# A change to a kernel

A Trainium2 kernel in Tile for eight cores. Each change is traced through the code before it is run; then its result is given, and at the end why.

## The inputs

From the reference program:

~~~python
kernel_name = 'mk_decoder_preln_d1_seqx_r4_c11409'
~~~

The reference program's inputs, by name, type and shape, before any split over the cores:

~~~text
x: bfloat16 [8, 256, 256]
ctx_768: bfloat16 [8, 256, 192]
L0_attn_W_qkvb: bfloat16 [256, 3088]
L0_attn_W_o: bfloat16 [1024, 256]
L0_attn_ln_g: bfloat16 [256]
L0_attn_ln_b: bfloat16 [256]
L0_xattn_Wq: bfloat16 [256, 1024]
L0_xattn_Wk: bfloat16 [192, 1024]
L0_xattn_Wv: bfloat16 [192, 1024]
L0_xattn_Wout: bfloat16 [1024, 256]
L0_xattn_bout: bfloat16 [256]
L0_ffn_router_w: bfloat16 [256, 8]
L0_ffn_w1: bfloat16 [8, 256, 1024]
L0_ffn_w2: bfloat16 [8, 1024, 256]
~~~

## The kernel

This version passes the check below.

~~~python
import numpy as np
from concourse import mybir
import concourse.bass as bass
BF = mybir.dt.bfloat16
F32 = mybir.dt.float32
U32 = mybir.dt.uint32
AF = mybir.ActivationFunctionType
OP = mybir.AluOpType
AX = mybir.AxisListType
MESH = ("core_a", "core_b", "hbm")
GROUPS = [list(range(8))]
def input_shard_spec():
    return {
        "L0_xattn_Wq": (None, MESH),
        "L0_xattn_Wk": (None, MESH),
        "L0_xattn_Wv": (None, MESH),
        "L0_ffn_w1": (MESH, None, None),
        "L0_ffn_w2": (MESH, None, None),
    }
def _consts():
    import ml_dtypes
    p = np.arange(128)
    t, b = p // 16, p % 16
    same_b = b[:, None] == b[None, :]
    strict = same_b & (t[:, None] < t[None, :])
    incl = same_b & (t[:, None] <= t[None, :])
    same_t = t[:, None] == t[None, :]
    l1 = same_t & (b[:, None] < b[None, :])
    u = t[:, None] < t[None, :]
    blk = np.zeros((128, 2))
    blk[:64, 0] = 1
    blk[64:, 1] = 1
    iota = np.broadcast_to(np.arange(1, 257), (128, 256))
    cb = np.concatenate([np.eye(128), -1.0 * strict, incl, blk, l1, u, same_t, np.ones((128, 128)), iota], axis=1)
    cf = np.concatenate([
        np.eye(128), np.ones((128, 128)),
        np.broadcast_to(np.arange(8), (128, 8)),
        1 + p[:, None] + 128 * np.arange(16)[None, :],
        np.broadcast_to(256.0 * np.arange(8) + 1, (128, 8)),
    ], axis=1)
    spread = np.zeros((8, 4, 2, 64))
    for h in range(8):
        spread[h, h // 2, h % 2] = 1
    own = np.zeros((8, 128, 256), np.float32)
    for c in range(8):
        m = np.zeros((2, 8, 8))
        m[:, :, c] = 1
        own[c, :, :128] = m.reshape(1, 128)
        m = np.zeros((2, 8, 8))
        m[:, c, :] = 1
        own[c, :, 128:] = m.reshape(1, 128)
    return (cb.astype(ml_dtypes.bfloat16), cf.astype(np.float32), own, spread.reshape(8, 512).astype(ml_dtypes.bfloat16))
def kernel(tc, ins, outs):
    nc = tc.nc
    out = outs[0]
    EPS = 1e-5
    GAP_LN = 9
    LAG = 2
    SM = 1.5 / float(np.sqrt(128.0))
    KN2 = (60.0 / (16.0 * SM)) ** 2
    cb_np, cf_np, own_np, cs_np = _consts()
    cb_d = nc.inline_tensor(cb_np)
    cf_d = nc.inline_tensor(cf_np)
    own_d = nc.inline_tensor(own_np)
    cs_d = nc.inline_tensor(cs_np)
    pid_a = nc.sync.partition_id()
    import contextlib
    import itertools
    with contextlib.ExitStack() as es:
        P = lambda name, bufs=1: es.enter_context(tc.sbuf_pool(name=name, bufs=bufs))
        wp = P("weights")
        st = P("state")
        tmp = P("tmp", 2)
        tmp3 = P("tmp3", 4)
        tmp1 = P("tmp1", 1)
        psS = es.enter_context(tc.psum_pool(name="psS", bufs=3))
        psO = es.enter_context(tc.psum_pool(name="psO", bufs=3))
        psM = es.enter_context(tc.psum_pool(name="psM", bufs=2))
        cur = {"p": "s"}
        def M(name, dt=F32, n=512, tag=None):
            tag = tag or cur["p"]
            pool = {"s": psS, "o": psO, "m": psM}[tag]
            return pool.tile([128, n], dt, name=name, tag=tag)
        zero = wp.tile([128, 512], BF, name="zero")
        nc.vector.memset(zero[:], 0.0)
        ones1 = wp.tile([1, 512], BF, name="ones1")
        nc.vector.memset(ones1[:], 1.0)
        neg1 = wp.tile([128, 1], F32, name="neg1")
        nc.vector.memset(neg1[:], -1.0)
        xt = [st.tile([128, 256], BF, name=f"xt{g}") for g in range(2)]
        def load_x(g):
            src = ins["x"][:, 128 * g:128 * g + 128, :].rearrange("t (b r) d -> t b r d", r=8)
            nc.sync.dma_start(out=xt[g][:], in_=src[:, :, bass.ds(pid_a, 1), :].rearrange("t b o d -> t (b o) d"))
        load_x(0)
        idt = wp.tile([128, 128], BF, name="idt")
        nc.scalar.dma_start(out=idt[:], in_=cb_d[:, 0:128])
        wqkv = [wp.tile([128, 2, 1544], BF, name=f"wqkv{hf}") for hf in range(2)]
        wsrc = ins["L0_attn_W_qkvb"].rearrange("(k p) n -> p k n", p=128)
        cm = wp.tile([128, 258], BF, name="cm")
        ctx = wp.tile([128, 16, 192], BF, name="ctx")
        csrc = ins["ctx_768"].rearrange("b s c -> (b s) c").rearrange("(p j) c -> p j c", j=16)
        for hf in range(2):
            for k in range(2):
                nc.sync.dma_start(out=wqkv[hf][:, k, :], in_=wsrc[:, k, 1544 * hf:1544 * hf + 1544])
            if hf == 0:
                nc.sync.dma_start(out=cm[:], in_=cb_d[:, 128:386])
        nc.sync.dma_start(out=ctx[:], in_=csrc)
        load_x(1)
        cb = wp.tile([128, 768], BF, name="cb")
        nc.sync.dma_start(out=cb[:], in_=cb_d[:, 386:1154])
        cf = wp.tile([128, 288], F32, name="cf")
        nc.sync.dma_start(out=cf[:], in_=cf_d[:, :])
        spread = wp.tile([8, 512], BF, name="spread")
        nc.sync.dma_start(out=spread[:], in_=cs_d[:, :])
        vecs = wp.tile([128, 3, 256], BF, name="vecs")
        for i, nme in enumerate(("L0_attn_ln_g", "L0_attn_ln_b", "L0_xattn_bout")):
            nc.sync.dma_start(out=vecs[:, i], in_=ins[nme].rearrange("(o n) -> o n", o=1).to_broadcast([128, 256]))
        wkv = wp.tile([96, 2, 2, 128], BF, name="wkv")
        for i, nme in enumerate(("L0_xattn_Wk", "L0_xattn_Wv")):
            nc.sync.dma_start(out=wkv[:, :, i], in_=ins[nme].rearrange("(k p) n -> p k n", p=96))
        wo = wp.tile([128, 8, 256], BF, name="wo")
        nc.sync.dma_start(out=wo[:], in_=ins["L0_attn_W_o"].rearrange("(k p) n -> p k n", p=128))
        wq = wp.tile([128, 2, 128], BF, name="wq")
        nc.sync.dma_start(out=wq[:], in_=ins["L0_xattn_Wq"].rearrange("(k p) n -> p k n", p=128))
        wout = wp.tile([128, 8, 256], BF, name="wout")
        nc.sync.dma_start(out=wout[:], in_=ins["L0_xattn_Wout"].rearrange("(k p) n -> p k n", p=128))
        rw = wp.tile([128, 2, 8], BF, name="rw")
        nc.sync.dma_start(out=rw[:], in_=ins["L0_ffn_router_w"].rearrange("(k p) n -> p k n", p=128))
        w1 = wp.tile([128, 2, 1024], BF, name="w1")
        nc.sync.dma_start(out=w1[:], in_=ins["L0_ffn_w1"][0].rearrange("(k p) n -> p k n", p=128))
        w2 = wp.tile([128, 8, 256], BF, name="w2")
        nc.sync.dma_start(out=w2[:], in_=ins["L0_ffn_w2"][0].rearrange("(k p) n -> p k n", p=128))
        own = wp.tile([128, 256], F32, name="own")
        nc.sync.dma_start(out=own[:], in_=own_d[bass.ds(pid_a, 1)].rearrange("o p n -> (o p) n"))
        rwc = wp.tile([128, 2, 8], F32, name="rwc")
        ident = idt[:]
        maskT = cm[:, 0:256]
        blk2 = cm[:, 256:258]
        L1m, Um, STm = cb[:, 0:128], cb[:, 128:256], cb[:, 256:384]
        ones_b = cb[:, 384:512]
        iota = cb[:, 512:768]
        identf = cf[:, 0:128]
        ones_f = cf[:, 128:256]
        iota8 = cf[:, 256:264]
        slotid = cf[:, 264:280]
        mh = wp.tile([128, 1], F32, name="mh")
        nc.gpsimd.memset(mh[:], -0.5)
        mhalf = mh[:]
        def center_router():
            pc = M("prw", tag="o")
            for k in range(2):
                nc.tensor.matmul(pc[:, 0:8], lhsT=ones_b, rhs=rw[:, k, :], start=(k == 0), stop=(k == 1))
            mn = wp.tile([128, 8], F32, name="rwmean")
            nc.vector.tensor_scalar(mn[:], pc[:, 0:8], 1.0 / 256, None, OP.mult)
            nc.vector.tensor_tensor(rwc[:], rw[:], mn[:].unsqueeze(1).to_broadcast([128, 2, 8]), OP.subtract)
        def rstd_of(src, nm):
            s6 = tmp.tile([128, 6], F32, name=f"s6{nm}", tag=f"s6{nm[-1]}")
            nc.vector.bn_stats(s6[:], src)
            mv = tmp.tile([128, 2], F32, name=f"mv{nm}", tag=f"mv{nm[-1]}")
            nc.vector.bn_aggr(mv[:], s6[:])
            ve = tmp.tile([128, 1], F32, name=f"ve{nm}", tag=f"ve{nm[-1]}")
            nc.vector.tensor_scalar(ve[:], mv[:, 1:2], EPS, None, OP.add)
            rs = tmp.tile([128, 1], F32, name=f"rs{nm}", tag=f"rs{nm[-1]}")
            nc.gpsimd.tensor_tensor(rs[:], ve[:], mhalf, OP.pow)
            return mv[:, 0:1], rs[:]
        h32 = [st.tile([128, 256], F32, name=f"h32{g}") for g in range(2)]
        hT = [st.tile([128, 2, 128], BF, name=f"hT{g}") for g in range(2)]
        phi = [[st.tile([128, 8, 128], BF, name=f"phi{g}{hf}") for hf in range(2)] for g in range(2)]
        Y = [[st.tile([128, 512], BF, name=f"Y{g}{hf}") for hf in range(2)] for g in range(2)]
        AT = [st.tile([128, 16, 256], BF, name=f"AT{g}", tag=f"AT{g}") for g in range(2)]
        gam = [[st.tile([128, 8], F32, name=f"gam{g}{hf}") for hf in range(2)] for g in range(2)]
        rmB = [[st.tile([128, 512], BF, name=f"rmB{g}{hf}") for hf in range(2)] for g in range(2)]
        x1 = [st.tile([128, 256], F32, name=f"x1{g}") for g in range(2)]
        x1nT = [st.tile([128, 2, 128], BF, name=f"x1nT{g}") for g in range(2)]
        xall = [st.tile([128, 8, 2, 128], BF, name=f"xall{g}") for g in range(2)]
        w4 = [wqkv[hf][:].rearrange("p k (h c) -> p k h c", c=193) for hf in range(2)]
        wqk = [wp.tile([128, 2, 2, 512], BF, name=f"wqk{hf}") for hf in range(2)]
        def run(gen):
            for _ in gen:
                pass
        def wqk_copy(hf, k, kq, eng):
            off = 64 - 64 * kq
            eng(wqk[hf][:, k, kq, :].rearrange("p (h c) -> p h c", c=64), w4[hf][:, k, :, off:off + 64])
        def transpose_to(dst, src_bf, nm):
            pt = M(f"pt{nm}", BF, 1024)
            for k in range(2):
                nc.tensor.transpose(pt[:, 128 * k:128 * k + 128], src_bf[:, 128 * k:128 * k + 128], ident)
            return nc.vector.tensor_copy(dst[:].rearrange("p k n -> p (k n)"), pt[:, :256])
        def fw_ln(g):
            s6 = tmp.tile([128, 6], F32, name=f"s6a{g}", tag=f"s6{g}")
            nc.vector.bn_stats(s6[:], xt[g][:])
            yield
            mv = tmp.tile([128, 2], F32, name=f"mva{g}", tag=f"mv{g}")
            nc.vector.bn_aggr(mv[:], s6[:])
            yield
            ve = tmp.tile([128, 1], F32, name=f"vea{g}", tag=f"ve{g}")
            nc.vector.tensor_scalar(ve[:], mv[:, 1:2], EPS, None, OP.add)
            rs = tmp.tile([128, 1], F32, name=f"rsa{g}", tag=f"rs{g}")
            nc.gpsimd.tensor_tensor(rs[:], ve[:], mhalf, OP.pow)
            yield
            hb = tmp1.tile([128, 256], BF, name=f"hb{g}", tag=f"hb{g}")
            nc.vector.tensor_scalar(hb[:], xt[g][:], mv[:, 0:1], rs[:], OP.subtract, OP.mult)
            nc.gpsimd.tensor_scalar(h32[g][:], xt[g][:], mv[:, 0:1], rs[:], OP.subtract, OP.mult)
            yield
            transpose_to(hT[g], hb, f"h{g}")
        def fw_front(g, hf, kqs=(0, 1)):
            for kq in kqs:
                pk = M(f"pk{g}{hf}{kq}")
                nc.tensor.matmul(pk[:], lhsT=ones1[:, 0:128], rhs=ones1[:], start=True, stop=True, skip_group_check=True)
                if g == 0:
                    yield
                for jj in range(4):
                    for k in range(2):
                        nc.tensor.matmul(pk[:, 128 * jj:128 * jj + 128], lhsT=wqk[hf][:, k, kq, 128 * jj:128 * jj + 128], rhs=hT[g][:, k, :], start=False, stop=True, skip_group_check=True)
                e1 = tmp.tile([128, 512], F32, name=f"e1{g}{hf}{kq}", tag=f"e1{g}")
                nc.scalar.activation(e1[:], pk[:], AF.Exp, bias=neg1[:])
                yield
                if True:
                    nc.vector.scalar_tensor_tensor(phi[g][hf][:, 4 * kq:4 * kq + 4, :].rearrange("p b n -> p (b n)"), e1[:], 1.0, pk[:], OP.min, OP.max)
                yield
        def fw_beta(g, hf):
            sb = M(f"sb{g}{hf}")
            for k in range(2):
                nc.tensor.matmul(sb[:, 0:8], lhsT=hT[g][:, k, :], rhs=w4[hf][:, k, :, 192], start=(k == 0), stop=(k == 1))
            be = tmp.tile([128, 8], F32, name=f"be{g}{hf}", tag=f"be{g}")
            nc.scalar.activation(be[:], sb[:, 0:8], AF.Tanh, scale=0.5)
            yield
            sm = M(f"sm{g}{hf}")
            for j in range(8):
                nc.tensor.matmul(sm[:, 2 * j:2 + 2 * j], lhsT=phi[g][hf][:, j, :], rhs=blk2, start=True, stop=True)
            nk = tmp.tile([128, 16], F32, name=f"nk{g}{hf}", tag=f"nk{g}")
            nc.vector.tensor_copy(nk[:], sm[:, 0:16])
            rr = rrs[g, hf] = tmp.tile([128, 16], F32, name=f"rr{g}{hf}", tag=f"rr{g}")
            nc.vector.reciprocal(rr[:], nk[:])
            if g == 0 and hf == 1:
                yield
            nc.vector.scalar_tensor_tensor(be[:], be[:], 1.0, rr[:, 0:8], OP.add, OP.mult)
            nc.vector.scalar_tensor_tensor(gam[g][hf][:], be[:], 0.5, rr[:, 0:8], OP.mult, OP.mult)
            nks[g, hf] = nk
        def fw_v(g, hf):
            pv = M(f"pv{g}{hf}")
            for k in range(2):
                nc.tensor.matmul(pv[:], lhsT=hT[g][:, k, :], rhs=w4[hf][:, k, :, 128:192], start=(k == 0), stop=(k == 1))
            yield
            nc.vector.tensor_tensor(Y[g][hf][:].rearrange("p (h d) -> p h d", d=64), pv[:].rearrange("p (h d) -> p h d", d=64),
                                    nks[g, hf][:, 0:8].unsqueeze(2).to_broadcast([128, 8, 64]), OP.mult)
        nks = {}
        apool = {}
        rrs = {}
        def fw_gram(g, hf):
            for jj in range(2):
                yield
                pg = [M(f"pg{g}{hf}{jj}{r}", tag=("m" if g else None)) for r in range(2)]
                for q in range(2):
                    j = 2 * jj + q
                    for r in range(2):
                        ph = phi[g][hf][64 * r:64 * r + 64]
                        nc.tensor.matmul(pg[r][:, 256 * q:256 * q + 256].rearrange("p (a n) -> p a n", a=2), lhsT=ph[:, j, :],
                                         rhs=ph.rearrange("p (a j) n -> p a j n", a=2)[:, :, j, :], start=True, stop=True)
                for r in range(2):
                    for q in range(2):
                        hh = 2 * (2 * jj + q) + r
                        h = 8 * hf + hh
                        if r == 1 and hf + jj + q < 3:
                            raw = tmp.tile([128, 256], BF, name=f"raw{g}{h}", tag=f"raw{g}")
                            nc.scalar.activation(raw[:], pg[r][:, 256 * q:256 * q + 256], AF.Copy, scale=gam[g][hf][:, hh:hh + 1])
                            apool[g] = nc.gpsimd.tensor_tensor(AT[g][:, h, :], raw[:], maskT, OP.mult)
                        else:
                            nc.vector.scalar_tensor_tensor(AT[g][:, h, :], pg[r][:, 256 * q:256 * q + 256], gam[g][hf][:, hh:hh + 1], maskT, OP.mult, OP.mult)
        def fw_scale(g, hf, rr):
            run(fw_scale2(g, hf, rr))
        def fw_scale2(g, hf, rr):
            pr = M(f"pr{g}{hf}")
            nc.tensor.transpose(pr[:8, 0:128], rr[:, 8:16], identf)
            rT = tmp1.tile([8, 128], BF, name=f"rT{g}{hf}", tag=f"rT{g}{hf}")
            nc.vector.tensor_scalar(rT[:], pr[:8, 0:128], 0.125, None, OP.mult)
            yield
            yield
            pb = M(f"pb{g}{hf}")
            for j in range(4):
                nc.tensor.matmul(pb[:, 128 * j:128 * j + 128], lhsT=spread[:, 128 * j:128 * j + 128], rhs=rT[:], start=True, stop=True)
            nc.scalar.copy(rmB[g][hf][:], pb[:])
        def fw_iter(g, f, it, nch):
            w = 1024 // nch
            fn = [tmp.tile([128, w], BF, name=f"f{g}{it}{c}", tag=f"f{g}{c}") for c in range(nch)]
            pfs = []
            for c in range(nch):
                pf = M(f"pf{g}{it}{c}", tag="so"[c % 2])
                pfs.append(pf)
                yv = Y[g][c * w // 512][:, (c * w) % 512:(c * w) % 512 + w]
                onact = c % 2
                if onact:
                    nc.tensor.matmul(pf[:, :w], lhsT=ident, rhs=yv, start=True, stop=True, skip_group_check=True)
                for hh in range(w // 64):
                    h = c * (w // 64) + hh
                    mm = nc.tensor.matmul(pf[:, 64 * hh:64 * hh + 64], lhsT=AT[g][:, h, 0:128], rhs=f[c][:, 64 * hh:64 * hh + 64],
                                     start=not onact, stop=True, skip_group_check=True)
                if onact:
                    nc.scalar.copy(fn[c][:], pf[:, :w])
                else:
                    nc.vector.tensor_tensor(fn[c][:], yv, pf[:, :w], OP.add)
            return fn, mm
        def fw_back(g, f, nch):
            w = 1024 // nch
            oT = tmp1.tile([128, 8, 128], BF, name=f"oT{g}", tag=f"oT{g}")
            for c in range(2):
                yield
                po = M(f"po{g}{c}")
                for jj in range(4):
                    for r in range(2):
                        h = 2 * (4 * c + jj) + r
                        o0 = 64 * h % w
                        nc.tensor.matmul(po[64 * r:64 * r + 64, 128 * jj:128 * jj + 128], lhsT=f[64 * h // w][:, o0:o0 + 64], rhs=AT[g][:, h, 128:256], start=True, stop=True, skip_group_check=True)
                nc.vector.tensor_tensor(oT[:, 4 * c:4 * c + 4].rearrange("p a b -> p (a b)"), po[:], rmB[g][c][:], OP.mult)
            for _ in range(2):
                yield
            pa = M(f"pa{g}")
            for j in range(8):
                nc.tensor.matmul(pa[:, :256], lhsT=oT[:, j, :], rhs=wo[:, j, :], start=(j == 0), stop=(j == 7))
            y = tmp1.tile([128, 256], F32, name=f"y{g}", tag=f"y{g}")
            nc.vector.tensor_tensor(y[:], h32[g][:], pa[:, :256], OP.add)
            mu, rs = rstd_of(y[:], f"b{g}")
            u = tmp1.tile([128, 256], F32, name=f"u{g}", tag=f"u{g}")
            nc.vector.scalar_tensor_tensor(u[:], y[:], mu, vecs[:, 0], OP.subtract, OP.mult)
            xb = tmp1.tile([128, 256], F32, name=f"xb{g}", tag=f"xb{g}")
            with tc.issue_after(apool[0].ins):
                nc.gpsimd.tensor_tensor(xb[:], xt[g][:], vecs[:, 1], OP.add)
            nc.vector.scalar_tensor_tensor(x1[g][:], u[:], rs, xb[:], OP.mult, OP.add)
            mu, rs = rstd_of(x1[g][:], f"c{g}")
            xn = tmp1.tile([128, 256], BF, name=f"xn{g}", tag=f"xn{g}")
            nc.vector.tensor_scalar(xn[:], x1[g][:], mu, rs, OP.subtract, OP.mult)
            for _ in range(GAP_LN):
                yield
            transpose_to(x1nT[g], xn, f"x{g}")
            with tc.collective(replica_groups=GROUPS, shared_outs=[xall[g][:]], sems=1) as cc:
                n = cc.remote_dma_broadcast_einops(xall[g][:], x1nT[g][:], remote_sem=cc.sems[0], repeat="R p k n -> S p R k n")
                cc.wait_inc(cc.sems[0], n, acquire=[xall[g][:]])
        ctxT = [st.tile([128, 2048], BF, name=f"ctxT{k}", tag=f"ctxT{k}") for k in range(2)]
        KT = st.tile([128, 2048], BF, name="KT")
        V = st.tile([128, 16, 129], BF, name="V")
        nc.gpsimd.memset(V[:, :, 128:129], 1.0)
        def ctx_t():
            for jj in range(4):
                for k in range(2):
                    pt = M(f"pc{jj}{k}", BF, 1024)
                    for q in range(4):
                        nc.tensor.transpose(pt[:96, 128 * q:128 * q + 128], ctx[:, 4 * jj + q, 96 * k:96 * k + 96], ident)
                    nc.scalar.copy(ctxT[k][:96, 512 * jj:512 * jj + 512], pt[:96, :512])
                    yield
        def kproj():
            for c in range(4):
                pk = M(f"pkk{c}", tag="m")
                for k in range(2):
                    nc.tensor.matmul(pk[:], lhsT=wkv[:, k, 0], rhs=ctxT[k][:96, 512 * c:512 * c + 512], start=(k == 0), stop=(k == 1))
                nc.scalar.copy(KT[:, 512 * c:512 * c + 512], pk[:])
                yield
        def vproj():
            for c in range(4):
                pk = M(f"pvv{c}", tag="o")
                for q in range(4):
                    j = 4 * c + q
                    for k in range(2):
                        nc.tensor.matmul(pk[:, 128 * q:128 * q + 128], lhsT=ctxT[k][:96, 128 * j:128 * j + 128], rhs=wkv[:, k, 1], start=(k == 0), stop=(k == 1))
                nc.scalar.copy(V[:, 4 * c:4 * c + 4, 0:128], pk[:].rearrange("p (a b) -> p a b", a=4))
                yield
        sno = [st.tile([128, 16], BF, name=f"sno{g}") for g in range(2)]
        reo = [st.tile([128, 8, 16], BF, name=f"reo{g}") for g in range(2)]
        for g in range(2):
            nc.gpsimd.memset(sno[g][:], 0.0)
        def guard():
            pm = M("pgm", tag="m")
            for k in range(2):
                nc.tensor.matmul(pm[:, :128], lhsT=wq[:, k, :], rhs=wq[:, k, :], start=(k == 0), stop=(k == 1))
            gm = tmp1.tile([128, 128], BF, name="gm", tag="gm")
            nc.scalar.copy(gm[:], pm[:, :128])
            kks = []
            for c in range(4):
                yield
                pk = M(f"pgk{c}", tag="m")
                nc.tensor.matmul(pk[:], lhsT=gm[:], rhs=KT[:, 512 * c:512 * c + 512], start=True, stop=True)
                kk = tmp1.tile([128, 512], BF, name=f"kk{c}", tag=f"kk{c}")
                nc.vector.tensor_tensor(kk[:], pk[:], KT[:, 512 * c:512 * c + 512], OP.mult)
                kks.append(kk)
            yield
            pn = M("pgn", tag="m")
            for c in range(4):
                for q in range(4):
                    nc.tensor.matmul(pn[:, 4 * c + q:4 * c + q + 1], lhsT=kks[c][:, 128 * q:128 * q + 128], rhs=ones_b[:, 0:1], start=True, stop=True, skip_group_check=True)
            km = tmp1.tile([128, 1], F32, name="km", tag="km")
            nc.vector.reduce_max(km[:], pn[:, 0:16], axis=AX.X)
            fl = tmp1.tile([128, 1], BF, name="fl", tag="fl")
            nc.vector.tensor_scalar(fl[:], km[:], KN2, None, OP.is_ge)
            yield
            pz = M("pgz", tag="m")
            nc.tensor.matmul(pz[:, 0:1], lhsT=ones_b, rhs=fl[:], start=True, stop=True)
            for g in range(2):
                nc.vector.tensor_scalar(sno[g][:, 8:9], pz[:, 0:1], 0.5, None, OP.is_ge)
        aT = [st.tile([128, 8, 128], BF, name=f"aT{g}") for g in range(2)]
        aR = [st.tile([128, 8, 128], BF, name=f"aR{g}") for g in range(2)]
        def qproj(g):
            qT = tmp1.tile([128, 2, 512], BF, name=f"qT{g}", tag=f"qT{g}")
            for c in range(2):
                pq = M(f"pq{g}{c}")
                for k in range(2):
                    nc.tensor.matmul(pq[:].rearrange("p (r n) -> p r n", r=4), lhsT=wq[:, k, :], rhs=xall[g][:, 4 * c:4 * c + 4, k, :], start=(k == 0), stop=(k == 1))
                nc.scalar.copy(qT[:, c], pq[:])
            return qT
        lastpr = [None]
        def attn(g, qT):
            po = [M(f"po{g}{b}", tag="o") for b in range(3)]
            for b in range(3):
                nc.tensor.matmul(po[b][:, 0:387], lhsT=zero[:, 0:128], rhs=zero[:, 0:387], start=True, stop=True, skip_group_check=True)
            prs = {}
            def scores(n):
                j, c = n // 2, n % 2
                pS = M(f"pS{g}{j}{c}", tag="s")
                nc.tensor.matmul(pS[:], lhsT=KT[:, 128 * j:128 * j + 128], rhs=qT[:, c, :], start=True, stop=True)
                prs[n] = lastpr[0] = tmp3.tile([128, 512], BF, name=f"pr{g}{j}{c}", tag="pr")
                nc.scalar.activation(prs[n][:], pS[:], AF.Exp, scale=SM)
            for n in range(LAG):
                scores(n)
            for n in range(32):
                if n + LAG < 32:
                    scores(n + LAG)
                j, c = n // 2, n % 2
                for rr in range(4):
                    r = 4 * c + rr
                    nc.tensor.matmul(po[r // 3][:, 129 * (r % 3):129 * (r % 3) + 129], lhsT=prs[n][:, 128 * rr:128 * rr + 128], rhs=V[:, j, :], start=False, stop=True, skip_group_check=True)
                yield
            rl = tmp.tile([128, 8], F32, name=f"rl{g}", tag=f"rl{g}")
            for b in range(3):
                nr = 3 if b < 2 else 2
                pv = po[b][:, 0:129 * nr].rearrange("p (r n) -> p r n", n=129)
                nc.vector.reciprocal(rl[:, 3 * b:3 * b + nr], pv[:, :, 128])
                if b == 2:
                    for r in range(6, 8):
                        nc.scalar.activation(aT[g][:, r, :], pv[:, r - 6, 0:128], AF.Copy, scale=rl[:, r:r + 1])
                    continue
                nc.vector.tensor_tensor(aT[g][:, 3 * b:3 * b + nr, :], pv[:, :, 0:128], rl[:, 3 * b:3 * b + nr].unsqueeze(2).to_broadcast([128, nr, 128]), OP.mult)
            exchange(g)
        def exchange(g):
            with tc.collective(replica_groups=GROUPS, shared_outs=[aR[g][:]], sems=1) as cc:
                n = cc.remote_dma_broadcast_einops(aR[g][:], aT[g][:], remote_sem=cc.sems[0], rearrange="R p S n -> S p R n")
                cc.wait_inc(cc.sems[0], n, acquire=[aR[g][:]])
        def attn_max(g):
            cur["p"] = "s"
            qT = tmp1.tile([128, 2, 512], BF, name=f"qT{g}", tag=f"qT{g}")
            for c in range(2):
                pq = M(f"fq{g}{c}")
                for k in range(2):
                    nc.tensor.matmul(pq[:].rearrange("p (r n) -> p r n", r=4), lhsT=wq[:, k, :], rhs=xall[g][:, 4 * c:4 * c + 4, k, :], start=(k == 0), stop=(k == 1))
                nc.vector.tensor_copy(qT[:, c], pq[:])
            for r in range(8):
                q = qT[:, r // 4, 128 * (r % 4):128 * (r % 4) + 128]
                m4 = tmp.tile([128, 4], F32, name=f"m4{g}{r}", tag="m4")
                for c in range(4):
                    pS = M(f"fS{g}{r}{c}")
                    nc.tensor.matmul(pS[:], lhsT=q, rhs=KT[:, 512 * c:512 * c + 512], start=True, stop=True)
                    nc.vector.reduce_max(m4[:, c:c + 1], pS[:], axis=AX.X)
                nb = tmp.tile([128, 1], F32, name=f"nb{g}{r}", tag="nb")
                nc.vector.reduce_max(nb[:], m4[:], axis=AX.X)
                nc.vector.tensor_scalar(nb[:], nb[:], -SM, None, OP.mult)
                po = M(f"fo{g}{r}", tag="o")
                for c in range(4):
                    pS = M(f"fT{g}{r}{c}")
                    nc.tensor.matmul(pS[:], lhsT=q, rhs=KT[:, 512 * c:512 * c + 512], start=True, stop=True)
                    pr = tmp3.tile([128, 512], BF, name=f"fp{g}{r}{c}", tag="pr")
                    nc.scalar.activation(pr[:], pS[:], AF.Exp, bias=nb[:], scale=SM)
                    pt = M(f"ft{g}{r}{c}", BF, 1024, tag="m")
                    for b in range(4):
                        nc.tensor.transpose(pt[:, 128 * b:128 * b + 128], pr[:, 128 * b:128 * b + 128], ident)
                    pT = tmp3.tile([128, 512], BF, name=f"fU{g}{r}{c}", tag="pr")
                    nc.vector.tensor_copy(pT[:], pt[:, 0:512])
                    for b in range(4):
                        nc.tensor.matmul(po[:, 0:129], lhsT=pT[:, 128 * b:128 * b + 128], rhs=V[:, 4 * c + b, :], start=(c + b == 0), stop=(c + b == 6))
                rl = tmp.tile([128, 1], F32, name=f"fl{g}{r}", tag="frl")
                nc.vector.reciprocal(rl[:], po[:, 128:129])
                nc.vector.tensor_scalar(aT[g][:, r, :], po[:, 0:128], rl[:], None, OP.mult)
            exchange(g)
        x2 = [st.tile([128, 256], F32, name=f"x2{g}") for g in range(2)]
        gate = [st.tile([128, 1], F32, name=f"gate{g}") for g in range(2)]
        snx = [st.tile([128, 256], BF, name=f"snx{g}") for g in range(2)]
        rex = {}
        fi = [st.tile([128, 1], F32, name=f"fi{g}") for g in range(2)]
        def warm(n, rhs, name, tag="m"):
            pw = M(name, tag=tag)
            for _ in range(n):
                nc.tensor.matmul(pw[:], lhsT=zero[:, 0:128], rhs=rhs, start=True, stop=True)
        def post(g):
            rex[g] = st.tile([128, 8, 256], BF, name=f"rex{g}", tag=f"rex{g}")
            xb = tmp1.tile([128, 256], F32, name=f"xc{g}", tag=f"xb{g}")
            nc.gpsimd.tensor_tensor(xb[:], x1[g][:], vecs[:, 2], OP.add)
            aX = tmp1.tile([128, 8, 128], BF, name=f"aX{g}", tag=f"oT{g}")
            for hf in range(2):
                paT = M(f"paT{g}{hf}", BF, 1024)
                for h in range(4):
                    nc.tensor.transpose(paT[:, 128 * h:128 * h + 128], aR[g][:, 4 * hf + h, :], ident)
                (nc.scalar.copy if hf else nc.vector.tensor_copy)(aX[:, 4 * hf:4 * hf + 4].rearrange("p a b -> p (a b)"), paT[:, 0:512])
            yield
            yield
            px = M(f"px{g}")
            for h in range(8):
                nc.tensor.matmul(px[:, :256], lhsT=aX[:, h, :], rhs=wout[:, h, :], start=(h == 0), stop=(h == 7))
            nc.vector.tensor_tensor(x2[g][:], xb[:], px[:, :256], OP.add)
            yield
            yield
            pt = M(f"ptf{g}")
            xT = tmp1.tile([128, 256], F32, name=f"xT{g}", tag=f"xT{g}")
            for k in range(2):
                nc.tensor.transpose(pt[:, 128 * k:128 * k + 128], x2[g][:, 128 * k:128 * k + 128], identf)
            nc.scalar.copy(xT[:], pt[:, :256])
            yield
            pL = M(f"pL{g}")
            for k in range(2):
                nc.tensor.matmul(pL[:, 0:8], lhsT=xT[:, 128 * k:128 * k + 128], rhs=rwc[:, k, :], start=(k == 0), stop=(k == 1))
            mu, rs = rstd_of(x2[g][:], f"d{g}")
            m8 = tmp.tile([128, 8], F32, name=f"m8{g}", tag=f"m8{g}")
            nc.vector.max(m8[:], pL[:, 0:8])
            i8 = tmp.tile([128, 8], U32, name=f"i8{g}", tag=f"i8{g}")
            nc.vector.max_index(i8[:], m8[:], pL[:, 0:8])
            nc.vector.tensor_copy(fi[g][:], i8[:, 0:1])
            nc.vector.tensor_scalar(sno[g][:, 0:8], iota8, fi[g][:], None, OP.is_equal)
            nc.vector.tensor_scalar(snx[g][:], x2[g][:], mu, rs, OP.subtract, OP.mult)
            with tc.collective(replica_groups=GROUPS, shared_outs=[reo[g][:], rex[g][:]], sems=2) as cc:
                n0 = cc.remote_dma_broadcast_einops(reo[g][:], sno[g][:], remote_sem=cc.sems[0], repeat="R p n -> S p R n")
                n1 = cc.remote_dma_broadcast_einops(rex[g][:], snx[g][:], remote_sem=cc.sems[1], repeat="R p n -> S p R n")
                cc.wait_inc(cc.sems[0], n0, acquire=[reo[g][:]])
                cc.wait_inc(cc.sems[1], n1, acquire=[rex[g][:]])
            nm = tmp.tile([128, 1], F32, name=f"nm{g}", tag=f"nm{g}")
            nc.vector.tensor_scalar(nm[:], m8[:, 0:1], -1.0, rs, OP.mult, OP.mult)
            ex = tmp.tile([128, 8], F32, name=f"ex{g}", tag=f"ex{g}")
            se = tmp.tile([128, 1], F32, name=f"se{g}", tag=f"se{g}")
            nc.scalar.activation(ex[:], pL[:, 0:8], AF.Exp, bias=nm[:], scale=rs, accum_out=se[:])
            nc.vector.reciprocal(gate[g][:], se[:])
            if g == 1:
                gd = tmp.tile([128, 8], F32, name="gd", tag=f"gd{g}")
                nc.scalar.activation(gd[:], ex[:], AF.Gelu_apprx_tanh)
        def moe(load_flag):
            OH = [reo[g][:, :, 0:8] for g in range(2)]
            tot = [tmp1.tile([128, 8], BF, name=f"tot{g}", tag=f"tot{g}") for g in range(2)]
            t1 = tmp1.tile([128, 128], F32, name="t1", tag="t1")
            oo = tmp1.tile([128, 128], F32, name="oo", tag="oo")
            pp = M("pp")
            pg = [pp[:, 64 * g:64 * g + 64].rearrange("p (r e) -> p r e", e=8) for g in range(2)]
            pa = pp[:, 0:128].rearrange("p (i e) -> p i e", e=8)
            v3 = lambda tl, g: tl[:, 64 * g:64 * g + 64].rearrange("p (r e) -> p r e", e=8)
            kw = dict(stop=True, skip_group_check=True)
            for g in range(2):
                with nc.allow_low_precision("small integer counts are exact in bf16"):
                    nc.vector.reduce_sum(tot[g][:], OH[g].rearrange("p r e -> p e r"), axis=AX.X)
                if g == 0:
                    nc.tensor.matmul(pa, lhsT=Um, rhs=tot[0][:].unsqueeze(1).to_broadcast([128, 16, 8]), start=True, **kw)
                    nc.tensor.matmul(pg[1], lhsT=STm, rhs=tot[0][:].unsqueeze(1).to_broadcast([128, 8, 8]), start=False, **kw)
                if g == 1 and load_flag:
                    warm(9, zero[:], "warm3")
                for r in range(7):
                    nc.tensor.matmul(pg[g][:, r + 1:, :], lhsT=ident, rhs=OH[g][:, r:r + 1, :].to_broadcast([128, 7 - r, 8]), start=False, **kw)
                nc.tensor.matmul(pg[g], lhsT=L1m, rhs=tot[g][:].unsqueeze(1).to_broadcast([128, 8, 8]), start=False, **kw)
                if g == 1:
                    nc.tensor.matmul(pa, lhsT=Um, rhs=tot[1][:].unsqueeze(1).to_broadcast([128, 16, 8]), start=False, **kw)
                nc.vector.tensor_tensor(v3(t1, g), OH[g], v3(own, g), OP.mult)
                nc.gpsimd.tensor_tensor(v3(oo, g), OH[g], v3(own[:, 128:256], g), OP.mult)
            pos = tmp1.tile([128, 128], F32, name="pos", tag="pos")
            nc.scalar.copy(pos[:], pp[:, 0:128])
            t2 = tmp1.tile([128, 128], F32, name="t2", tag="t2")
            nc.vector.scalar_tensor_tensor(t2[:], pp[:, 0:128], 1.0, t1[:], OP.add, OP.mult)
            pe = tmp1.tile([128, 16], F32, name="pe", tag="pe")
            nc.vector.reduce_sum(pe[:], t2[:].rearrange("p (i e) -> p i e", e=8), axis=AX.X)
            npe = tmp1.tile([128, 16], F32, name="npe", tag="npe")
            nc.gpsimd.tensor_scalar(npe[:], pe[:], -1.0, None, OP.mult)
            sel = st.tile([128, 16, 256], BF, name="sel", tag="AT0")
            onact = (5, 9, 13)
            for i in range(16):
                if i in onact:
                    ab = tmp.tile([128, 256], BF, name=f"ab{i}", tag="ab")
                    nc.scalar.activation(ab[:], iota, AF.Abs, bias=npe[:, i:i + 1])
                    nc.scalar.activation(sel[:, i, :], ab[:], AF.Relu, scale=-1.0, bias=1.0)
                else:
                    lastsel = nc.vector.tensor_scalar(sel[:, i, :], iota, pe[:, i:i + 1], None, OP.is_equal)
            if load_flag:
                warm(5, zero[:], "warm4")
            pX = [M(f"pX{k}", tag="o") for k in range(2)]
            for i in range(16):
                for k in range(2):
                    nc.tensor.matmul(pX[k][:, :256], lhsT=rex[i // 8][:, i % 8, 128 * k:128 * k + 128], rhs=sel[:, i, :], start=(i == 0), stop=(i == 15))
            xin = tmp1.tile([128, 2, 256], BF, name="xin", tag="xin")
            nc.vector.tensor_copy(xin[:, 0], pX[0][:, :256])
            nc.scalar.copy(xin[:, 1], pX[1][:, :256])
            bad = None
            if load_flag:
                fs = tmp1.tile([128, 1], F32, name="fs", tag="fs")
                nc.vector.reduce_sum(fs[:], reo[1][:, :, 8], axis=AX.X)
                fsi = tmp1.tile([128, 1], mybir.dt.int32, name="fsi", tag="fsi")
                nc.vector.tensor_copy(fsi[:], fs[:])
                bad = nc.values_load(fsi[0:1, 0:1], min_val=0, max_val=8)
            nc.gpsimd.tensor_tensor(oo[:], pos[:], oo[:], OP.mult)
            gi = tmp1.tile([128, 2], F32, name="gi", tag="gi")
            with tc.issue_after(lastsel.ins):
                nc.vector.tensor_reduce(gi[:], oo[:].rearrange("p (g j) -> p g j", g=2), axis=AX.X, op=OP.add)
            gb = tmp1.tile([128, 2], F32, name="gb", tag="gb")
            nc.vector.tensor_scalar(gb[:], gi[:], 256.0, 8192.0, OP.is_ge, OP.mult)
            nc.vector.tensor_tensor(gi[:], gi[:], gb[:], OP.add)
            dg = tmp1.tile([128, 2, 128], F32, name="dg", tag="dg")
            for g in range(2):
                nc.vector.tensor_scalar(gb[:, g:g + 1], fi[g][:], 256.0, 1.0, OP.mult, OP.add)
                nc.vector.tensor_tensor(gi[:, g:g + 1], gi[:, g:g + 1], gb[:, g:g + 1], OP.add)
                nc.vector.tensor_scalar(dg[:, g], identf, gi[:, g:g + 1], None, OP.mult)
            pG = M("pG", tag="m")
            nc.tensor.matmul(pG[:, :256], lhsT=ones_f, rhs=dg[:].rearrange("p g n -> p (g n)"), start=True, stop=True)
            gidx = tmp1.tile([128, 256], mybir.dt.float16, name="gidx", tag="gidx")
            nc.vector.tensor_copy(gidx[:], pG[:, :256])
            selT = st.tile([128, 16, 256], BF, name="selT", tag="AT1")
            for i in list(range(0, 16, 2)) + list(range(1, 16, 2)):
                nc.vector.tensor_scalar(selT[:, i, :], gidx[:], slotid[:, i:i + 1], None, OP.is_equal)
            yall = [st.tile([128, 8, 256], BF, name=f"yall{sb}", tag=f"ctxT{sb}") for sb in range(2)]
            hid = [tmp1.tile([128, 8, 128], BF, name=f"hid{sb}", tag=f"hid{sb}") for sb in range(2)]
            ysb = [tmp1.tile([128, 256], BF, name=f"ysb{sb}", tag=f"ysb{sb}") for sb in range(2)]
            for sb in range(2):
                for fb in range(2):
                    pH = M(f"pH{sb}{fb}")
                    for q in range(4):
                        f0 = 128 * (4 * fb + q)
                        for k in range(2):
                            nc.tensor.matmul(pH[:, 128 * q:128 * q + 128], lhsT=w1[:, k, f0:f0 + 128], rhs=xin[:, k, 128 * sb:128 * sb + 128], start=(k == 0), stop=(k == 1))
                    nc.scalar.activation(hid[sb][:, 4 * fb:4 * fb + 4, :].rearrange("p a b -> p (a b)"), pH[:], AF.Gelu_apprx_tanh)
            for sb in range(2):
                pY = M(f"pY{sb}", tag="m")
                for f in range(8):
                    nc.tensor.matmul(pY[:, :256], lhsT=hid[sb][:, f, :], rhs=w2[:, f, :], start=(f == 0), stop=(f == 7))
                nc.scalar.copy(ysb[sb][:], pY[:, :256])
            with tc.collective(replica_groups=GROUPS, shared_outs=[yall[0][:], yall[1][:]], sems=2) as cc:
                ns = [cc.remote_dma_broadcast_einops(yall[sb][:], ysb[sb][:], remote_sem=cc.sems[sb], repeat="R p n -> S p R n") for sb in range(2)]
                for sb in range(2):
                    cc.wait_inc(cc.sems[sb], ns[sb], acquire=[yall[sb][:]])
            fin = [tmp1.tile([128, 256], BF, name=f"fin{g}", tag=f"fin{g}") for g in range(2)]
            fall = [st.tile([128, 8, 256], BF, name=f"fall{g}", tag=f"rex{g}") for g in range(2)]
            if load_flag:
                warm(6, zero[:], "warm5")
            pF = [M(f"pF{g}") for g in range(2)]
            for sb in range(2):
                for g in range(2):
                    for i in range(8):
                        nc.tensor.matmul(pF[g][:, :256], lhsT=selT[:, 2 * i + sb, 128 * g:128 * g + 128], rhs=yall[sb][:, i, :], start=(sb == 0 and i == 0), stop=(sb == 1 and i == 7))
                    if sb:
                        nc.vector.scalar_tensor_tensor(fin[g][:], pF[g][:, :256], gate[g][:], x2[g][:], OP.mult, OP.add)
            with tc.collective(replica_groups=GROUPS, shared_outs=[fall[0][:], fall[1][:]], sems=2) as cc:
                ns = [cc.remote_dma_broadcast_einops(fall[g][:], fin[g][:], remote_sem=cc.sems[g], repeat="R p n -> S p R n") for g in range(2)]
                for g in range(2):
                    cc.wait_inc(cc.sems[g], ns[g], acquire=[fall[g][:]])
            for g in range(2):
                dst = out[:, 128 * g:128 * g + 128, :].rearrange("t (b r) d -> t b (r d)", r=8)
                (nc.sync if g else nc.scalar).dma_start(out=dst, in_=fall[g][:].rearrange("p r d -> p (r d)"))
            return bad
        def zip_run(a, b, ta, tb, start=0):
            for n, _ in enumerate(a):
                if n >= start:
                    cur["p"] = tb
                    next(b, None)
                cur["p"] = ta
            cur["p"] = tb
            run(b)
            cur["p"] = ta
        sc1 = []
        def pause(n):
            for _ in range(n):
                yield
        def h1_rest():
            f = Y[1]
            ch = [chain(c) for c in range(2)]
            next(sc1[0])
            next(gr[1][0], None)
            yield
            next(sc1[1])
            next(gr[1][1])
            yield
            next(gr[1][1])
            yield
            next(ch[0])
            yield
            next(gr[1][1], None)
            yield
            next(ch[0])
            yield
            n = 0
            for k in range(8):
                for _ in range(1 + k % 2):
                    next(ch[1 - n % 2], None)
                    n += 1
                if k in (4, 6):
                    run(sc1[k // 2 - 2])
                yield
            for x in ch:
                run(x)
            run(sc1[0])
            run(sc1[1])
            f = fin_f
            for _ in fw_back(1, f, 2):
                yield
        fin_f = [None, None]
        def chain(c):
            f = Y[1][c]
            for it in range(7):
                t = tmp.tile([128, 512], BF, name=f"f1{it}{c}", tag=f"f1{c}")
                pf = M(f"pf1{it}{c}")
                for hh in range(8):
                    nc.tensor.matmul(pf[:, 64 * hh:64 * hh + 64], lhsT=AT[1][:, 8 * c + hh, 0:128], rhs=f[:, 64 * hh:64 * hh + 64], start=True, stop=True, skip_group_check=True)
                nc.vector.tensor_tensor(t[:], Y[1][c][:], pf[:], OP.add)
                f = fin_f[c] = t
                yield
        def use(tag, gen, n=1):
            old, cur["p"] = cur["p"], tag
            for _ in range(n):
                next(gen, None)
            cur["p"] = old
        fr = [[[fw_front(g, hf, (kq,)) for kq in range(2)] for hf in range(2)] for g in range(2)]
        fb = [[fw_beta(g, hf) for hf in range(2)] for g in range(2)]
        fv = [[fw_v(g, hf) for hf in range(2)] for g in range(2)]
        ln = [fw_ln(g) for g in range(2)]
        ct, kp, vp, gd = ctx_t(), kproj(), vproj(), guard()
        gr = [[fw_gram(g, hf) for hf in range(2)] for g in range(2)]
        VC, SC = nc.vector.tensor_copy, nc.scalar.copy
        E = mybir.EngineType
        with tc.manual_schedule(engines={E.PE, E.Activation, E.DVE, E.Pool}):
            use("s", fr[0][0][0])
            use("s", fr[0][0][1])
            warm(8, zero[:], "warm0")
            use("s", ln[0], 5)
            for k in range(2):
                wqk_copy(0, k, 0, VC)
                wqk_copy(0, k, 1, SC)
            wqk_copy(1, 0, 0, VC)
            use("s", fr[0][0][0])
            use("s", fr[0][0][1])
            use("s", fr[0][0][0])
            use("s", fr[0][0][1])
            use("o", fb[0][0])
            use("o", fv[0][0])
            use("m", fr[0][1][0])
            use("m", fr[0][1][1])
            warm(3, zero[:], "warm6", "s")
            wqk_copy(1, 1, 0, SC)
            wqk_copy(1, 1, 1, VC)
            wqk_copy(1, 0, 1, VC)
            use("o", fb[0][0])
            use("m", fr[0][1][0])
            use("m", fr[0][1][1])
            use("m", fr[0][1][0])
            use("m", fr[0][1][1])
            use("s", gr[0][0], 2)
            use("o", fb[0][1])
            warm(3, zero[:], "warm8", "o")
            use("o", fb[0][1])
            use("o", fv[0][0])
            use("s", gr[0][0])
            use("o", fb[0][1])
            use("o", fv[0][1])
            use("o", fv[0][1])
            use("s", gr[0][1], 2)
            warm(2, zero[:], "warm9", "o")
            use("m", gr[0][1])
            use("o", ct, 1)
            warm(3, zero[:], "warm10", "o")
            cur["p"] = "s"
            f = [Y[0][c // 2][:, 256 * (c % 2):256 * (c % 2) + 256] for c in range(4)]
            sc = [fw_scale2(0, hf, rrs[0, hf]) for hf in range(2)]
            for it in range(7):
                f, mm = fw_iter(0, f, it, 4)
                use("m", ct)
                if it >= 1:
                    use("m", sc[(it - 1) // 3])
                use("m", ln[1], 1)
        with tc.manual_schedule(engines={E.PE}):
            bk = fw_back(0, f, 4)
            use("s", bk, 3)
            use("m", kp, 2)
            use("s", bk, 2)
            use("m", kp, 2)
            use("m", fr[1][0][0])
            use("m", fr[1][0][1])
            use("o", fb[1][0])
            use("o", vp, 2)
            run(bk)
            use("o", vp)
            use("m", fr[1][0][0])
            use("m", fr[1][0][1])
            use("s", fr[1][1][0])
            use("s", fr[1][1][1])
            use("o", fb[1][1])
            use("s", fr[1][1][0])
            use("s", fr[1][1][1])
            use("o", vp, 3)
            use("m", gd)
            use("m", fv[1][0])
            use("m", fb[1][0])
            use("m", fv[1][0])
            center_router()
            sc1 += [fw_scale2(1, hf, rrs[1, 0]) if hf == 0 else None for hf in range(2)]
            cur["p"] = "s"
            q0 = qproj(0)
            use("m", fv[1][1])
            use("m", fb[1][1])
            use("m", fv[1][1])
            sc1[1] = fw_scale2(1, 1, rrs[1, 1])
            use("m", gr[1][0], 2)
            cur["p"] = "s"
            zip_run(attn(0, q0), h1_rest(), "s", "m")
            use("m", gd, 2)
            q1 = qproj(1)
            zip_run(attn(1, q1), itertools.chain(gd, pause(2), post(0)), "s", "m", 1)
            cur["p"] = "s"
            warm(9, lastpr[0][:], "warm1")
            for n, _ in enumerate(post(1)):
                if n in (1, 3, 4):
                    warm(2 if n == 1 else 1, zero[:], f"warm2{n}")
            bad = moe(True)
        with tc.If(bad > 0):
            for g in range(2):
                attn_max(g)
            for g in range(2):
                run(post(g))
            moe(False)
~~~

## The check

Each version is built for the chip and then run in the instruction-level simulator with its race detector on. The run must end, and the outputs must be finite and agree with the reference within bounds. A version can fail by a data race, a semaphore race, a deadlock, NaN or inf, wrong values, a read of memory that it has not written, or a refusal by the build. The simulator fills memory that was never written with NaN and refuses most reads of bytes that still belong to an earlier tile. Tile gives a tile its slot at its first write; tiles of one tag take their slots in the order in which the code first writes them, while other ready work may be reordered; a deadlock over slots is found when the kernel is built. The race detector takes semaphore waits and drains, with what follows from them, as order. Queue order serves between TensorE's matmuls and transposes, except in the row-tile case below; on another engine it does not order a compute instruction's write after an earlier compute instruction's read, whatever the distance. It also counts as data races, when nothing orders them, two engines on one PSUM bank and 32-partition quadrant, reads included; two matmuls from different row tiles of one tiling mode into one bank and quadrant; and two Pool instructions in which different Q7 cores both read or both write the same 16 partitions, the cores being counted from each operand's start partition. A wait on an engine's compute instruction covers its earlier compute instructions. Most reads of SBUF or PSUM bytes last written under another tensor's name are refused, padding included.

## Change 1, to the kernel above

~~~diff
--- before.py
+++ after.py
@@ -215,7 +215,7 @@
                 e1 = tmp.tile([128, 512], F32, name=f"e1{g}{hf}{kq}", tag=f"e1{g}")
                 nc.scalar.activation(e1[:], pk[:], AF.Exp, bias=neg1[:])
                 yield
-                if True:
+                with after_x1n(g):
                     nc.vector.scalar_tensor_tensor(phi[g][hf][:, 4 * kq:4 * kq + 4, :].rearrange("p b n -> p (b n)"), e1[:], 1.0, pk[:], OP.min, OP.max)
                 yield
         def fw_beta(g, hf):
@@ -247,6 +247,9 @@
         nks = {}
         apool = {}
         rrs = {}
+        x1n_i = []
+        def after_x1n(g):
+            return tc.issue_after(x1n_i[0].ins) if g else contextlib.nullcontext()
         def fw_gram(g, hf):
             for jj in range(2):
                 yield
@@ -331,7 +334,7 @@
             nc.vector.tensor_scalar(xn[:], x1[g][:], mu, rs, OP.subtract, OP.mult)
             for _ in range(GAP_LN):
                 yield
-            transpose_to(x1nT[g], xn, f"x{g}")
+            x1n_i.append(transpose_to(x1nT[g], xn, f"x{g}"))
             with tc.collective(replica_groups=GROUPS, shared_outs=[xall[g][:]], sems=1) as cc:
                 n = cc.remote_dma_broadcast_einops(xall[g][:], x1nT[g][:], remote_sem=cc.sems[0], repeat="R p k n -> S p R k n")
                 cc.wait_inc(cc.sems[0], n, acquire=[xall[g][:]])
@@ -667,20 +670,30 @@
         def h1_rest():
             f = Y[1]
             ch = [chain(c) for c in range(2)]
+            for _ in range(2):
+                next(fv[1][1], None)
+                next(fb[1][1], None)
+                yield
+            sc1.extend(fw_scale2(1, hf, rrs[1, hf]) for hf in range(2))
+            next(gr[1][0])
+            next(gr[1][0])
+            yield
+            center_router()
+            next(gr[1][0], None)
+            yield
+            next(gd)
+            next(gr[1][1])
+            yield
+            next(gr[1][1])
+            yield
+            next(ch[0])
+            yield
+            next(gr[1][1], None)
+            yield
+            next(ch[0])
+            yield
             next(sc1[0])
-            next(gr[1][0], None)
-            yield
             next(sc1[1])
-            next(gr[1][1])
-            yield
-            next(gr[1][1])
-            yield
-            next(ch[0])
-            yield
-            next(gr[1][1], None)
-            yield
-            next(ch[0])
-            yield
             n = 0
             for k in range(8):
                 for _ in range(1 + k % 2):
@@ -780,7 +793,6 @@
             use("o", fb[1][0])
             use("o", vp, 2)
             run(bk)
-            use("o", vp)
             use("m", fr[1][0][0])
             use("m", fr[1][0][1])
             use("s", fr[1][1][0])
@@ -789,21 +801,12 @@
             use("s", fr[1][1][0])
             use("s", fr[1][1][1])
             use("o", vp, 3)
-            use("m", gd)
             use("m", fv[1][0])
             use("m", fb[1][0])
             use("m", fv[1][0])
-            center_router()
-            sc1 += [fw_scale2(1, hf, rrs[1, 0]) if hf == 0 else None for hf in range(2)]
             cur["p"] = "s"
             q0 = qproj(0)
-            use("m", fv[1][1])
-            use("m", fb[1][1])
-            use("m", fv[1][1])
-            sc1[1] = fw_scale2(1, 1, rrs[1, 1])
-            use("m", gr[1][0], 2)
-            cur["p"] = "s"
-            zip_run(attn(0, q0), h1_rest(), "s", "m")
+            zip_run(attn(0, q0), h1_rest(), "s", "m", -1)
             use("m", gd, 2)
             q1 = qproj(1)
             zip_run(attn(1, q1), itertools.chain(gd, pause(2), post(0)), "s", "m", 1)
~~~

### Trace

1. Hunks in order.
 - `fw_front`: `if True:` becomes `with after_x1n(g):` around the phi write (DVE; reads e1 and PSUM pk).
 - New list `x1n_i` and helper `after_x1n`.
 - `fw_back` appends the DVE copy returned by `transpose_to` to `x1n_i`.
 - `h1_rest` gains the fv/fb steps of g=1 half 1, the building of `sc1`, two `gr[1][0]` steps, `center_router()` and `next(gd)`; the two first `sc1` steps move below the chain starts.
 - One `use("o", vp)` goes.
 - The main body loses `use("m", gd)`, `center_router()`, the sc1 building, the fv/fb steps and `use("m", gr[1][0], 2)`; `zip_run` of attn(0) gets start -1.

2. Does `x1n_i[0]` exist at its first use with g=1? `after_x1n(0)` returns `contextlib.nullcontext()`, and `contextlib` is imported in the kernel body. For g=1, the first `next` on `fr[1][0][0]` runs the pk matmuls and the e1 activation, then yields before the `with`. Between it and the second `next` stands `run(bk)`, which passes the `GAP_LN` yields and executes `x1n_i.append(...)`. The element is there, and `transpose_to` already returns the instruction of `tensor_copy`. No yield lies inside the `with`, so it does not leak.

3. Can the new DVE edge close a cycle? phi of g=1 must follow the x1nT[0] copy on DVE. Tiles pk100 and pk101 hold both "m" slots until their phi. What does the copy need? `pa0`, the layer norm and `ptx0`, all through `run(bk)` with `cur["p"]` equal to "s". The kproj tiles of tag "m" were all written earlier (four `next` calls for c=0..3). Between pk101 and the copy, PE writes only "o" tiles (sb10, pvv0, pvv1) and "s" tiles. None needs an "m" slot, so the edge has no return path.

4. vproj count. The calls are now 2 + 3 = 5. Calls 1 to 4 write c=0..3 and call 5 ends the generator. All 16 blocks of V are written before attn(0). Without the removed call the count still suffices.

5. `fv[1][1]` and `fb[1][1]` in `h1_rest`. fb's first step (sb, tanh) still ran under `use("o", fb[1][1])`.
 - Trip 0: `next(fv)` writes pv11 in an "m" slot; `next(fb)` writes sm11 in the other, then nk, rr and gam, and sets `nks[1, 1]`.
 - Trip 1: `next(fv)` writes Y[1][1] from pv11 and nks; `next(fb, None)` returns None.
 
 The key exists before it is read. After that, `sc1.extend(...)` reads `rrs[1, 0]`, set by the second `use("m", fb[1][0])`, and `rrs[1, 1]`, set on trip 0. Tag rr1 has two slots for two tiles.

6. Gram steps. `fw_gram` yields at the head of each jj. For `gr[1][0]`, the first call does nothing, the second does jj=0 and the third (`next(gr[1][0], None)`) does jj=1. `gr[1][1]` gets a head step, jj=0 and jj=1 in that order. `next(ch[0])` reads AT[1] for h 0..7, all written by `gr[1][0]`; chain 1 starts only after `gr[1][1]` has finished. Nothing is read before it is written.

7. `sc1` priming. Each generator takes one `next` before the k loop, and `run(sc1[k // 2 - 2])` at k=4 and 6 finishes both. rmB[1] is written before `fw_back(1, ...)` reads it. The pr tiles are of tag "m", evacuated by the rT write on DVE. Two extra tiles in that rotation hold nothing long.

8. `gd`. `next(gd)` runs pgm and the gm copy up to the first yield; then `use("m", gd, 2)` does c=0 and 1 as before. Its tag "m" is explicit. The order of consumers is kept.

9. The position of `center_router()`. What slot does it ask for, and who holds it? Its line is `pc = M("prw", tag="o")`. The explicit tag wins over `cur["p"]` by `tag = tag or cur["p"]`, so running under "m" does not redirect it. The pool is `psO`, `bufs=3`.

 attn(0) begins with `po = [M(f"po{g}{b}", tag="o") for b in range(3)]` and writes all three in the zero matmuls `nc.tensor.matmul(po[b][:, 0:387], ...)` before its first yield. Each tile is [128, 512] fp32, 2 KiB per partition, one bank. The three "o" slots are then held by po00, po01 and po02.

10. When are they freed? The last accesses to po are after the 32 trips: `nc.vector.reciprocal(rl..., pv[:, :, 128])`, the multiplies and the ACT copies. They need every accumulating matmul up to n=31.

11. When is prw first written? Does start=-1 let `h1_rest` run ahead of attn? `zip_run` reads `for n, _ in enumerate(a): if n >= start:`. The first n is 0 and appears only after attn has reached its first yield, so -1 behaves as 0. Running by hand:
 - n=0: fv/fb trip 0.
 - n=1: trip 1.
 - n=2: sc1 and two gram steps.
 - n=3: `center_router()`.
 
 At n=3 the PE stream has attn trips 0..3 behind it and trips 4..31 ahead.

12. Could PE go on with trips 4..31 first? The block is `with tc.manual_schedule(engines={E.PE})`, so PE keeps the written order. The prw matmul with `start=(k == 0)` needs an "o" slot; the slot needs po released; po's release needs PE matmuls of trips 4..31, which stand behind prw on the same engine. That is a cycle. The earlier "o" tiles (pvv3, sb11 and the like) do not help: po00 to po02 can be written only when those have left all three slots.

 The total of psS 3 + psO 3 + psM 2 is 8 banks, which by the Trainium skill's PSUM page is all a partition has, so there is no spare bank.

13. Was this closed before? In the version before, `center_router()` stood ahead of `qproj(0)` and of attn(0): prw was written, read by the `mn` tensor_scalar on DVE, and released before the po tiles asked for their slots. The move removes exactly that.

14. Remaining places. rwc is read only in `post`, which comes later, so the data order would hold. The new DVE edge and the reordered steps add no unordered access in the printed lines.

15. Weighing. The slot cycle of step 12 does not depend on timing: PE order is fixed and the three "o" slots are all occupied at n=3. It is met while the kernel is being built, ahead of any simulated race or value. No competing fault was found. The forecast is a deadlock over the "o" slots, with prw waiting for po of attn(0).

Verdict before the run: it deadlocks (chance of passing: 4 in 100).

### Result

The version deadlocked.

~~~text
concourse.bass_interp.DeadlockException: Deadlock detected!
Tile prw_1017 (needed by I-1018, InstMatmult from kernel.py::152) is waiting for a slot of tag 'o' of pool 'psO' (bufs=3); all of that tag's slots are held by po00_938, po01_939, po02_940.
If the tiles on a line above must be live at the same time, raise bufs= for their tag or give some of them another tag.
Core 0, ins I-1019, InstMatmult from kernel.py::152 deadlocked waiting for instruction I-1018, InstMatmult from kernel.py::152 to start in instruction I-1019
Core 0, ins I-1021, InstTensorScalarPtr from kernel.py::154 deadlocked waiting for instruction I-1019, InstMatmult from kernel.py::152 to complete in instruction I-1021
Core 0, ins I-1022, InstTensorTensor from kernel.py::155 deadlocked waiting for instruction I-1021, InstTensorScalarPtr from kernel.py::154 to complete in instruction I-1022
Core 0, ins I-1025, InstMatmult from kernel.py::261 deadlocked waiting for instruction I-1019, InstMatmult from kernel.py::152 to start in instruction I-1025
Core 0, ins I-1026, InstMatmult from kernel.py::261 deadlocked waiting for instruction I-1025, InstMatmult from kernel.py::261 to start in instruction I-1026
Core 0, ins I-1027, InstMatmult from kernel.py::261 deadlocked waiting for instruction I-1025, InstMatmult from kernel.py::261 to start in instruction I-1027
Core 0, ins I-1028, InstMatmult from kernel.py::261 deadlocked waiting for instruction I-1026, InstMa
~~~

## Trying a fix

Steps 9 to 12 of the trace found this fault. The message's `prw_1017` is their `pc = M("prw", tag="o")`; I-1018 and I-1019, both line 152, are its two matmuls; `po00_938`, `po01_939` and `po02_940` fill `psO` (bufs=3). Line 261 is the queued gram work.

~~~diff
--- before.py
+++ after.py
@@ -148,5 +148,5 @@
         mhalf = mh[:]
         def center_router():
-            pc = M("prw", tag="o")
+            pc = M("prw", tag="m")
             for k in range(2):
                 nc.tensor.matmul(pc[:, 0:8], lhsT=ones_b, rhs=rw[:, k, :], start=(k == 0), stop=(k == 1))
~~~

`prw` now joins the two-slot "m" rotation after the jj=0 gram tiles, whose readers on ACT and DVE need no later PE work; the `mn` read frees it in turn. Every other tile of `h1_rest` is already "m", so none asks for a held "o" slot, and the bank total stays 8. `rwc` is still written before `post`. The risk left is a fault in the moved steps or the new DVE edge that the build stop hid. Chance of passing: 90 in 100.

The patched version passed the check.

The pass confirms that with `prw` in `psM` the build completes and the moved steps with the new DVE edge hold in the simulator; the patched version was not run on a chip. The patch cures the fault, writes no explicit order edge and keeps all of the change; it gives up only the separate pool. Since `prw` now shares the two "m" slots, it waits for a reader of the earlier gram tiles, and a later "m" tile waits for the `mn` read. The printed lines show no second place to mend.

## Why change 1 failed

A tile takes its slot at its first write and keeps it until its last use. The first half of this rule is given with the check; the message shows the second, since the po tiles still hold their slots with their accumulation unfinished. Where PE order is fixed, a tile whose tag's slots are all held must therefore not be asked for ahead of the PE work that frees every one of them. Before the change `center_router()` stood ahead of `qproj(0)` and attn(0), and the DVE read that frees prw needed nothing that stood behind it.

On a chip. The build stops while the instructions are being ordered, so no program exists and nothing reaches a chip.

The trace in hindsight. The forecast was right, and by the true cause. Steps 9 to 12 decided it.

Recounting bears out the start=-1 reading, the five vproj calls and the third `gr[1][0]` step. The following details of the trace do not hold as written, and none changes its conclusion. Step 3 says that pa0 and the layer norm run through `run(bk)`; they are issued by `use("s", bk, 2)`, before pk100 is written, and ptx0, its copy and the collective that sends x1nT[0] are left to `run(bk)`. For the same reason the `run(bk)` of step 2 passes only what is left of the `GAP_LN` yields, the first having been reached by `use("s", bk, 2)`. Step 5 speaks of a second `use("m", fb[1][0])`; there is only one, which is the second step of that generator after `use("o", fb[1][0])`. The "two extra tiles" of step 7 are not new to the "m" rotation: both `pr` tiles were in it before the change and only move later. The pass of the patched version agrees with steps 2, 3, 5, 6 and 7 in what they concluded: the `x1n_i` edge closes no cycle, and `nks`, `rrs` and the gram order hold. The trace named no second fault, and none showed.

To carry over. When a helper that writes a tile is moved under a fixed engine order, check the slots of its tag: one must be freed by work that does not stand behind that write. Tiles that an interleaved generator keeps until its end do not free one in time.
